# Order of the DMA transpose, tile loads and output stores in the sync engine's second-layer loop

A Trainium2 kernel in raw Bass, reviewed for correctness before it was run.

## The reference

~~~python
import numpy as np
import jax
import jax.numpy as jnp
def _softmax(x, axis=-1):
    return jax.nn.softmax(x, axis=axis)
def _gelu(x):
    return jax.nn.gelu(x, approximate=True)
def _silu(x):
    return jax.nn.silu(x)
def _sigmoid(x):
    return jax.nn.sigmoid(x)
def _layernorm(x, axis=-1, eps=1e-05):
    m = jnp.mean(x, axis=axis, keepdims=True)
    v = jnp.var(x, axis=axis, keepdims=True)
    return (x - m) / jnp.sqrt(v + eps)
def _scatter_add(tgt, idx, src, axis=0):
    return tgt.at[idx].add(src)
def _segment_sum(src, seg, n):
    return jax.ops.segment_sum(src, seg, n)
kernel_name = 'mk_cond_seq_d2_seqx_r4_830f2a'
def setup_inputs(seed: int=0):
    np.random.seed(seed)
    _w = jnp.asarray
    def _rec_inputs():
        import jax
        import jax.numpy as jnp
        _rk = jax.random.key(seed)
        x = 7.22e-05 + 1 * jax.random.normal(jax.random.fold_in(_rk, 1), (8, 512, 256), jnp.float32)
        _lenS = 512 - jax.random.randint(jax.random.fold_in(_rk, 7), (8,), 0, max(1, 512 // 4) + 1, jnp.int32)
        _lenS2 = 512 - jax.random.randint(jax.random.fold_in(_rk, 8), (8,), 0, max(1, 512 // 4) + 1, jnp.int32)
        cond_256 = -0.0209273 + 1.04763 * jax.random.normal(jax.random.fold_in(_rk, 11), (8, 64), jnp.float32)
        return (x, cond_256)
    x, cond_256 = _rec_inputs()
    def _L0_cond_setup():
        import jax, jax.numpy as jnp
        import numpy as np
        from math import sqrt
        D_MODEL = 256
        N_HEADS = 16
        D_T = 64
        D_HID = 4 * D_MODEL
        EPS = 1e-06
        def _rmsnorm(x):
            return x * jax.lax.rsqrt(jnp.mean(x * x, axis=-1, keepdims=True) + EPS)
        def _ada_rmsnorm(x, t, gamma_w, beta_w):
            gamma = (t @ gamma_w.T)[:, None, :]
            beta = (t @ beta_w.T)[:, None, :]
            return gamma * _rmsnorm(x) + beta
        def _attention(x, W_q, W_k, W_v, W_o):
            b, l, dm = x.shape
            d_head = dm // N_HEADS
            scale = sqrt(N_HEADS / dm)
            def split(y):
                return y.reshape(b, l, N_HEADS, d_head).transpose(0, 2, 1, 3)
            q = split(x @ W_q.T)
            k = split(x @ W_k.T)
            v = split(x @ W_v.T)
            attn = jax.nn.softmax(scale * jnp.einsum('bnqd,bnkd->bnqk', q, k), axis=-1)
            o = jnp.einsum('bnqk,bnkd->bnqd', attn, v)
            o = o.transpose(0, 2, 1, 3).reshape(b, l, dm)
            return o @ W_o.T
        def _swiglu(x, gate_w, hidden_w, out_w, out_b):
            return jax.nn.silu(x @ gate_w.T) * (x @ hidden_w.T) @ out_w.T + out_b
        key = jax.random.key(seed)
        ks = jax.random.split(key, 16)
        s = 0.02
        inp = {'x': jax.random.normal(ks[0], (4, 512, D_MODEL), dtype=jnp.float32), 't': jax.random.normal(ks[1], (4, D_T), dtype=jnp.float32), 'attn_gamma_w': jax.random.normal(ks[2], (D_MODEL, D_T), dtype=jnp.float32) * s, 'attn_beta_w': jax.random.normal(ks[3], (D_MODEL, D_T), dtype=jnp.float32) * s, 'W_q': jax.random.normal(ks[4], (D_MODEL, D_MODEL), dtype=jnp.float32) * s, 'W_k': jax.random.normal(ks[5], (D_MODEL, D_MODEL), dtype=jnp.float32) * s, 'W_v': jax.random.normal(ks[6], (D_MODEL, D_MODEL), dtype=jnp.float32) * s, 'W_o': jax.random.normal(ks[7], (D_MODEL, D_MODEL), dtype=jnp.float32) * s, 'attn_alpha_w': jax.random.normal(ks[8], (D_MODEL, D_T), dtype=jnp.float32) * s, 'ffn_gamma_w': jax.random.normal(ks[9], (D_MODEL, D_T), dtype=jnp.float32) * s, 'ffn_beta_w': jax.random.normal(ks[10], (D_MODEL, D_T), dtype=jnp.float32) * s, 'gate_w': jax.random.normal(ks[11], (D_HID, D_MODEL), dtype=jnp.float32) * s, 'hidden_w': jax.random.normal(ks[12], (D_HID, D_MODEL), dtype=jnp.float32) * s, 'out_w': jax.random.normal(ks[13], (D_MODEL, D_HID), dtype=jnp.float32) * s, 'out_b': jnp.zeros((D_MODEL,), dtype=jnp.float32), 'ffn_alpha_w': jax.random.normal(ks[14], (D_MODEL, D_T), dtype=jnp.float32) * s}
        return inp
    _L0_cond_all = _L0_cond_setup()
    _L0_cond_in = {k: v for k, v in _L0_cond_all.items() if k in ('attn_gamma_w', 'attn_beta_w', 'W_q', 'W_k', 'W_v', 'W_o', 'attn_alpha_w', 'ffn_gamma_w', 'ffn_beta_w', 'gate_w', 'hidden_w', 'out_w', 'out_b', 'ffn_alpha_w')}
    del _L0_cond_all
    def _L1_cond_setup():
        import jax, jax.numpy as jnp
        import numpy as np
        EPS = 1e-06
        def act_quant(x):
            scale = 127.0 / jnp.clip(jnp.max(jnp.abs(x), axis=-1, keepdims=True), 1e-05, None)
            return jnp.clip(jnp.round(x * scale), -128.0, 127.0) / scale
        def weight_quant(w):
            scale = 1.0 / jnp.clip(jnp.mean(jnp.abs(w)), 1e-05, None)
            return jnp.clip(jnp.round(w * scale), -1.0, 1.0) / scale
        key = jax.random.key(seed)
        k0, k1, k2, k3, k4 = jax.random.split(key, 5)
        B, S, D, FF, C = (4, 1024, 256, 1024, 64)
        return {'x': jax.random.normal(k0, (B, S, D), jnp.float32), 'cond': jax.random.normal(k1, (B, C), jnp.float32), 'norm_w': jax.random.normal(k2, (D, C), jnp.float32) * 0.02, 'up_w': jax.random.normal(k3, (2 * FF, D), jnp.float32) * 0.02, 'down_w': jax.random.normal(k4, (D, FF), jnp.float32) * 0.02}
    _L1_cond_all = _L1_cond_setup()
    _L1_cond_in = {k: v for k, v in _L1_cond_all.items() if k in ('norm_w', 'up_w', 'down_w')}
    del _L1_cond_all
    return {'x': x, 'cond_256': cond_256, 'L0_cond_attn_gamma_w': _L0_cond_in['attn_gamma_w'], 'L0_cond_attn_beta_w': _L0_cond_in['attn_beta_w'], 'L0_cond_W_q': _L0_cond_in['W_q'], 'L0_cond_W_k': _L0_cond_in['W_k'], 'L0_cond_W_v': _L0_cond_in['W_v'], 'L0_cond_W_o': _L0_cond_in['W_o'], 'L0_cond_attn_alpha_w': _L0_cond_in['attn_alpha_w'], 'L0_cond_ffn_gamma_w': _L0_cond_in['ffn_gamma_w'], 'L0_cond_ffn_beta_w': _L0_cond_in['ffn_beta_w'], 'L0_cond_gate_w': _L0_cond_in['gate_w'], 'L0_cond_hidden_w': _L0_cond_in['hidden_w'], 'L0_cond_out_w': _L0_cond_in['out_w'], 'L0_cond_out_b': _L0_cond_in['out_b'], 'L0_cond_ffn_alpha_w': _L0_cond_in['ffn_alpha_w'], 'L1_cond_norm_w': _L1_cond_in['norm_w'], 'L1_cond_up_w': _L1_cond_in['up_w'], 'L1_cond_down_w': _L1_cond_in['down_w']}
def reference(x, cond_256, L0_cond_attn_gamma_w, L0_cond_attn_beta_w, L0_cond_W_q, L0_cond_W_k, L0_cond_W_v, L0_cond_W_o, L0_cond_attn_alpha_w, L0_cond_ffn_gamma_w, L0_cond_ffn_beta_w, L0_cond_gate_w, L0_cond_hidden_w, L0_cond_out_w, L0_cond_out_b, L0_cond_ffn_alpha_w, L1_cond_norm_w, L1_cond_up_w, L1_cond_down_w):
    import jax
    import jax.numpy as jnp
    def _L0_cond_ref(x, t, attn_gamma_w, attn_beta_w, W_q, W_k, W_v, W_o, attn_alpha_w, ffn_gamma_w, ffn_beta_w, gate_w, hidden_w, out_w, out_b, ffn_alpha_w):
        import jax, jax.numpy as jnp
        import numpy as np
        from math import sqrt
        D_MODEL = 256
        N_HEADS = 16
        D_T = 64
        D_HID = 4 * D_MODEL
        EPS = 1e-06
        def _rmsnorm(x):
            return x * jax.lax.rsqrt(jnp.mean(x * x, axis=-1, keepdims=True) + EPS)
        def _ada_rmsnorm(x, t, gamma_w, beta_w):
            gamma = (t @ gamma_w.T)[:, None, :]
            beta = (t @ beta_w.T)[:, None, :]
            return gamma * _rmsnorm(x) + beta
        def _attention(x, W_q, W_k, W_v, W_o):
            b, l, dm = x.shape
            d_head = dm // N_HEADS
            scale = sqrt(N_HEADS / dm)
            def split(y):
                return y.reshape(b, l, N_HEADS, d_head).transpose(0, 2, 1, 3)
            q = split(x @ W_q.T)
            k = split(x @ W_k.T)
            v = split(x @ W_v.T)
            attn = jax.nn.softmax(scale * jnp.einsum('bnqd,bnkd->bnqk', q, k), axis=-1)
            o = jnp.einsum('bnqk,bnkd->bnqd', attn, v)
            o = o.transpose(0, 2, 1, 3).reshape(b, l, dm)
            return o @ W_o.T
        def _swiglu(x, gate_w, hidden_w, out_w, out_b):
            return jax.nn.silu(x @ gate_w.T) * (x @ hidden_w.T) @ out_w.T + out_b
        a_alpha = (t @ attn_alpha_w.T)[:, None, :]
        x = x + a_alpha * _attention(_ada_rmsnorm(x, t, attn_gamma_w, attn_beta_w), W_q, W_k, W_v, W_o)
        f_alpha = (t @ ffn_alpha_w.T)[:, None, :]
        return x + f_alpha * _swiglu(_ada_rmsnorm(x, t, ffn_gamma_w, ffn_beta_w), gate_w, hidden_w, out_w, out_b)
    def _L1_cond_ref(x, cond, norm_w, up_w, down_w):
        import jax, jax.numpy as jnp
        import numpy as np
        EPS = 1e-06
        def act_quant(x):
            scale = 127.0 / jnp.clip(jnp.max(jnp.abs(x), axis=-1, keepdims=True), 1e-05, None)
            return jnp.clip(jnp.round(x * scale), -128.0, 127.0) / scale
        def weight_quant(w):
            scale = 1.0 / jnp.clip(jnp.mean(jnp.abs(w)), 1e-05, None)
            return jnp.clip(jnp.round(w * scale), -1.0, 1.0) / scale
        scale = cond @ norm_w.T + 1.0
        ms = jnp.mean(x * x, axis=-1, keepdims=True)
        h = x * (scale[:, None, :] * jax.lax.rsqrt(ms + EPS))
        u = h @ up_w.T
        val, gate = jnp.split(u, 2, axis=-1)
        h = val * jax.nn.gelu(gate, approximate=False)
        hq = h + jax.lax.stop_gradient(act_quant(h) - h)
        wq = down_w + jax.lax.stop_gradient(weight_quant(down_w) - down_w)
        y = hq @ wq.T
        return y + x
    x = _L0_cond_ref(x, cond_256, L0_cond_attn_gamma_w, L0_cond_attn_beta_w, L0_cond_W_q, L0_cond_W_k, L0_cond_W_v, L0_cond_W_o, L0_cond_attn_alpha_w, L0_cond_ffn_gamma_w, L0_cond_ffn_beta_w, L0_cond_gate_w, L0_cond_hidden_w, L0_cond_out_w, L0_cond_out_b, L0_cond_ffn_alpha_w)
    x = _L1_cond_ref(x, cond_256, L1_cond_norm_w, L1_cond_up_w, L1_cond_down_w)
    return x
_drawn_inputs = setup_inputs
def setup_inputs(seed=0):
    import zlib
    import numpy as np
    out = dict(_drawn_inputs(seed))
    spreads = {'L0_cond_out_b': (0.0, 0.1)}
    factors = {}
    for name, (base, spread) in spreads.items():
        noise = np.random.default_rng([zlib.crc32(name.encode()), seed]).standard_normal(out[name].shape)
        drawn = base * np.exp(spread * noise) if base else spread * noise
        out[name] = jnp.asarray(drawn.astype(out[name].dtype))
    for name, factor in factors.items():
        out[name] = (out[name] * factor).astype(out[name].dtype)
    return out
~~~

## The kernel before

This version passed the check below.

Parts that the change does not touch are left out, as marked.

~~~python
from contextlib import ExitStack
import concourse.bass as bass
from concourse import mybir
F32 = mybir.dt.float32
F32R = mybir.dt.float32r
F16 = mybir.dt.float16
BF16 = mybir.dt.bfloat16
ALU = mybir.AluOpType
ACT = mybir.ActivationFunctionType
AX_X = mybir.AxisListType.X
P = 128
EPS = 1e-6
QUANT_EPS = 1e-5
ROUND = 12582912.0
def build(nc, x, cond, w, out):
    B, S, D = x.shape
    C = cond.shape[1]
    F = w["gate_w"].shape[0]
    H = 16
    DH = D // H
    SCALE = (H / D) ** 0.5
    KD = D // P
    KF = F // P
    TT = S // P
    HT = P // DH
    NPART = 3
    KROWS = 6 * DH
    VW = 2 * DH
    Q_PARTS = (0, 1, 2, 0, 1, 0)
    K_PARTS = (0, 0, 0, 1, 1, 2)
    NCH = 2 * KF
    HALF = S // 2
    STEPS = 2 * H
    T_SQ1, T_XN1, T_XT1, T_H1, T_HH1, T_HL1 = 1, 2, 3, 4, 5, 5
    T_QK, T_V = (7, 8, 10, 11), (12, 13)
    T_MAX = 18
    GROUP = 4
    T_TURN = [T_MAX + 2 * GROUP * (g + 1) for g in range(H // GROUP)]
    T_ST = T_MAX + 11
    T_PV = T_ST + 2
    T_OT = T_PV + STEPS + 2
    T_OP = (T_OT + 3, T_OT + 4)
    T_SQ2, T_XN2, T_XT2, T_H2, T_HH2, T_HL2 = [T_OT + n for n in (6, 7, 8, 9, 10, 10)]
    T_GH = [T_OT + 13 + n - (n > 5) for n in range(NCH)]
    T_DOWN = [t + 2 for t in T_GH]
    T_BIAS = T_OT + 17
    Z_TERN = 4
    assert T_DOWN[-1] + 1 < 3 * STEPS
    KT = S // P
    NP_BUF = 6
    NG = H // GROUP
    KINDS = ("attn_gamma_w", "attn_beta_w", "ffn_gamma_w", "ffn_beta_w", "norm_w", "attn_alpha_w", "ffn_alpha_w")
    NSC = 5
    with ExitStack() as ctx:
        def sb(name, shape, dt=F32):
            return ctx.enter_context(nc.sbuf_tensor(name, shape, dt))
        def ps(name, shape, dt=F32):
            return ctx.enter_context(nc.psum_tensor(name, shape, dt))
        def sem(name):
            return ctx.enter_context(nc.semaphore(name))
        parts_d = nc.dram_tensor("parts_d", (B, 2, NPART, D, S), BF16).ap()
        v_d = nc.dram_tensor("v_d", (B, P, TT, H, VW), F32).ap()
        shift_d = nc.dram_tensor("shift_d", (B, NPART, H * TT, P), BF16).ap()
        alpha_d = nc.dram_tensor("alpha_d", (B, 3 * D), F32).ap()
        x2_d = nc.dram_tensor("x2_d", (B, S, D), F32).ap()
# ... lines 66 to 97 left out
        hs = [sb(f"hs{i}", [P, KD, S], F32R) for i in range(2)]
        qk3 = sb("qk3", [P, 2, NPART, S], BF16)
        v3 = sb("v3", [P, TT, H, VW])
        qst = sb("qst", [P, H, S], BF16)
        kst = sb("kst", [P, H, S], BF16)
        vst = sb("vst", [P, TT, H, VW])
        negmax = sb("negmax", [P, H, TT])
        shift32 = sb("shift32", [GROUP * TT, P])
        shift3 = sb("shift3", [GROUP * TT, NPART, P], BF16)
        oraw = sb("oraw", [P, S])
        orec = sb("orec", [P, TT, GROUP])
        o = sb("o", [P, TT, D])
        oT = hs
        th = sb("th", [P, 2, HALF])
        ug = sb("ug", [P, 2, HALF])
        xt = [t[:, :, :].rearrange("p n t -> p (n t)") for t in (th, ug)]
        xn_flat = xn[:, :, :].rearrange("p t d -> p (t d)")
        rest = xt + [xn_flat[:, 0:S], xn_flat[:, S:2 * S]]
        a32 = sb("a32", [P, 2, HALF])
        a2 = [sb(f"a2{i}", [P, 2, HALF], F32R) for i in range(2)]
        wdown = vst[:, :, :, :].rearrange("p t h w -> p (t h w)").bitcast(BF16)[:, 0:KF * D].rearrange("p (k n) -> p k n", n=D)
        ge = p32
        hb = [qst[:, 4 * i:4 * i + 4, :].bitcast(F32).rearrange("p a b -> p (a b)") for i in range(2)]
        q32 = [qst[:, 8 + 4 * i:12 + 4 * i, :].bitcast(F32).rearrange("p a b -> p (a b)") for i in range(2)]
        qi = [kst[:, 2 * i:2 * i + 2, :].rearrange("p a b -> p (a b)") for i in range(2)]
        qT = [kst[:, 4 + 2 * i:6 + 2 * i, :].rearrange("p a b -> p (a b)") for i in range(2)]
        qs = sb("qs", [P, TT, 4])
        stage_q = qst[:, :, :].rearrange("p h t -> p (h t)").bitcast(F32)
        stage_k = kst[:, :, :].rearrange("p h t -> p (h t)").bitcast(F32)
        raw_qkvo = stage_q[:, 0:4 * KD * D].rearrange("p (n i) -> p n i", i=D)
        raw_out = stage_q[:, 4 * KD * D:4 * KD * D + KD * F].rearrange("p (n i) -> p n i", i=F)
        raw_gh = stage_k.rearrange("p (n i) -> p n i", i=D)
        raw_up = stage_q.rearrange("p (n i) -> p n i", i=D)
        raw_down = stage_k[:, 0:KD * F]
        tern_t = stage_k[:, KD * F:2 * KD * F]
        tern = tern_t.bitcast(BF16)[:, 0:KD * F]
        core = ps("core", [P, 4, 512])
        smb = [core[:, n, :] for n in range(2)]
        stb = [core[:, 2 + n, :] for n in range(2)]
        core_flat = core[:, :, :].rearrange("p a b -> p (a b)")
        pvb = ps("pvb", [P, 512])
        gen = [ps(f"gen{i}", [P, 512]) for i in range(3)]
        xt_bank = gen[0][:, 0:KD * P]
        down_bank = gen[1][:, 0:D]
        XT_BANK, QK_BANK, V_BANK, OT_BANK, OP_BANK = (2, 0), (0, 1, 1, 2), (0, 2), (0, 1), (1, 2)
        Y_BANK = 2
        wbank = gen + [pvb]
        names = """past raw_ffn_load raw_up_load raw_down_load raw_qkvo_load cond_load ob_load ident_set consts_set cond_t cond_tc cw_t cw_tc
        tab_mm tab_copy row_mm row_copy row_ob alpha_stored kones
        wt_t wt_hi wt_lo cur_set cur2_set
        xa_load xr_load al_load sq1 ms1 rs1 xn1 xt1 h32_1 hh1 hl1
        qk_mm qk_h qk_r qk_m qk_l v_mm v_h parts0_st parts1_st v_st stack0_ld stack1_ld v0_ld v1_ld
        smax_mm smax shift_t shift_c shift_st shift_ld
        st_mm exp_ pv_mm o_raw o_tr o_rec o_norm
        o_t oh ol oproj xt_ x1_ x1b sq2 ms2 rs2 xn2 xt2 h32_2 hh2 hl2
        gh_mm tanh_ u_ a_ ah a_lo y_mm yt x2_ x2_st
        wsum wsum_mm wq_ tern tern_t_ tern_c up_t up_hi up_lo
        x2_ld0 x2_ld1 x2_ld2 x2_ld3 xr_ld0 xr_ld1 xr_ld2 xr_ld3 out_st0 out_st1 out_st2 out_st3
        sq3 ms3 rs3 xn3 xt3 h32_3 hh3 hl3 g_mm v2_mm gelu hmul amax qscale q32_ qclip qi_ q_tc d_mm final
        """.split()
        s = {n: sem(n) for n in names}
        def need(eng, name, per, b, k):
            v = b * per + k
            if isinstance(v, int) and (v <= 0 or b >= B):
                return
            eng.wait_ge(s[name], v)
        def ring(b, m):
            return (b * STEPS + m) % NP_BUF
        def past(eng, b):
            if not isinstance(b, int):
                eng.sem_inc(s["past"], 1)
        def run_pipeline(eng, iteration):
            for i in range(-1, B + 1):
                iteration(i, i >= 1, 0 <= i < B, i + 1 < B)
        def timeline(i, prev, here, prep):
            there = (prep, here, prev)
            def at(z, t):
                return [i + 1 - t // STEPS] if t % STEPS == z and there[t // STEPS] else []
            def stream(z, t0):
                third = next(n for n in range(3) if t0 <= z + n * STEPS < t0 + STEPS)
                return [(i + 1 - third, z + third * STEPS - t0)] if there[third] else []
            return at, stream
        L_SQ3, L_XN3, L_XT3, L_H3, L_HH3 = -3, -2, -2, -1, -1
        L_Q, L_QT, L_DOWN = 0, 1, 2
        def tiles_at(i, prev, here, nxt):
            def at(z, lag):
                n = (z - lag) // TT
                return [(i + n, (z - lag) % TT)] if (here, nxt, prev)[n] else []
            return at
        def groups(raw, rows, kchunks, dst):
            tiles = [(r, k) for k in range(kchunks) for r in range(rows)]
            return [([raw(r, k) for r, k in tiles[4 * g:4 * g + 4]],
                     [t[:, :, :].rearrange("p k n -> p (k n)")[:, 512 * g:512 * g + 512] for t in dst])
                    for g in range(len(tiles) // 4)]
        def cols(raw):
            return lambda r, k: raw[:, r, k * P:(k + 1) * P]
        WG = (groups(cols(raw_qkvo), 3 * KD, KD, wqkv)
              + groups(cols(raw_qkvo[:, 3 * KD:4 * KD, :]), KD, KD, wo)
              + groups(cols(raw_gh), 2 * KF, KD, wgh)
              + groups(cols(raw_out), KD, KF, wout))
        WG_UP = groups(cols(raw_up), 2 * KF, KD, wup)
        block = ctx.enter_context(nc.Block())
        def rows_of(t, b):
            return t[bass.ds(b, 1), :, :].rearrange("o (t p) d -> p (o t) d", p=P)
        @block.sync
        def _(sp):
            def need_sp(name, per, b, k):
                need(sp, name, per, b, k)
                past(sp, b)
            sp.dma_start(condr[:, :], cond).then_inc(s["cond_load"], 16)
            for i, n in enumerate(KINDS):
                sp.dma_start(cw[:, i, :, :], w[n].rearrange("(k p) c -> p k c", p=P)).then_inc(s["cond_load"], 16)
            sp.dma_start(obrow[:, :], w["out_b"].rearrange("(o d) -> o d", o=1).broadcast_to([B, D])).then_inc(s["ob_load"], 16)
            for i, n in enumerate(("W_q", "W_k", "W_v", "W_o")):
                sp.dma_start(raw_qkvo[:, KD * i:KD * i + KD, :], w[n].rearrange("(r p) i -> p r i", p=P)).then_inc(s["raw_qkvo_load"], 16)
            for i, n in enumerate(("gate_w", "hidden_w")):
                sp.dma_start(raw_gh[:, KF * i:KF * i + KF, :], w[n].rearrange("(r p) i -> p r i", p=P)).then_inc(s["raw_ffn_load"], 16)
            sp.dma_start(raw_out, w["out_w"].rearrange("(r p) i -> p r i", p=P)).then_inc(s["raw_ffn_load"], 16)
            sp.wait_ge(s["row_ob"], 1)
            sp.dma_start(alpha_d, arow[:, :]).then_inc(s["alpha_stored"], 16)
            sp.wait_ge(s["alpha_stored"], 16)
            def stack(b, tile):
                for n in range(2):
                    need_sp(f"parts{n}_st", 16 * KD, b, 16 * (tile + 1))
                need_sp("st_mm", 2 * STEPS, b - 1, HT * 4 * (tile + 1))
                for st, which, parts in ((qst, 0, Q_PARTS), (kst, 1, K_PARTS)):
                    for g, part in enumerate(parts):
                        sp.dma_start(st[g * DH:(g + 1) * DH, tile * HT:(tile + 1) * HT, :],
                                     parts_d[bass.ds(b, 1), which, part, tile * P:(tile + 1) * P, :].rearrange("o (h d) t -> d (o h) t", d=DH)).then_inc(s[f"stack{tile}_ld"], 16)
            def v_load(b, tile):
                need_sp("v_st", 16, b, 16)
                need_sp("pv_mm", NG * KT, b - 1, NG * KT // 2 * (tile + 1))
                h0 = tile * HT
                sp.dma_start(vst[:, :, h0:h0 + HT, :],
                             v_d[bass.ds(b, 1), :, :, h0:h0 + HT, :].rearrange("o p t h w -> p (o t) (h w)")).then_inc(s[f"v{tile}_ld"], 16)
            def shift(b, g):
                n0, n1 = g * GROUP * TT, (g + 1) * GROUP * TT
                need_sp("shift_c", 4 * NG, b, 4 * (g + 1))
                sp.dma_start(shift_d[bass.ds(b, 1), :, n0:n1, :].rearrange("o n m t -> m (o n) t"), shift3[:, :, :]).then_inc(s["shift_st"], 16)
                need_sp("shift_st", 16 * (H // GROUP), b, 16 * (g + 1))
                need_sp("st_mm", 2 * STEPS, b - 1, 4 * GROUP * (g + 1))
                sp.dma_start(qst[KROWS:KROWS + NPART, g * GROUP:(g + 1) * GROUP, :],
                             shift_d[bass.ds(b, 1), :, n0:n1, :].rearrange("o n (h j) t -> (o n) h (j t)", h=GROUP)).then_inc(s["shift_ld"], 16)
            def store_parts(b, j):
                need_sp("qk_l", 2 * KD, b, j + 1)
                sp.dma_start(parts_d[bass.ds(b, 1), j % 2, :, (j // 2) * P:(j // 2 + 1) * P, :].rearrange("o n p t -> p (o n) t"),
                             qk3[:, j % 2, :, :]).then_inc(s[f"parts{j % 2}_st"], 16)
            def store_x2(b):
                need_sp("x2_", 2, b, 2)
                sp.dma_start(rows_of(x2_d, b), x1[:, :, :]).then_inc(s["x2_st"], 16)
            def iteration(i, prev, here, prep):
                last, nxt = i - 1, i + 1
                if not here and prev:
                    sp.wait_ge(s["st_mm"], 2 * STEPS * B)
                    sp.dma_start(raw_down.rearrange("p (r i) -> p r i", i=F), w["down_w"].rearrange("(r p) i -> p r i", p=P)).then_inc(s["raw_down_load"], 16)
                    sp.dma_start(raw_up, w["up_w"].rearrange("(r p) i -> p r i", p=P)).then_inc(s["raw_up_load"], 16)
                if prep:
                    need_sp("sq1", TT, nxt, 0)
                    need_sp("xn1", TT, nxt, 0)
                    sp.dma_start(xa[:, :, :], rows_of(x, nxt)).then_inc(s["xa_load"], 16)
                if not isinstance(i, int) or i >= 2:
                    store_x2(i - 2)
                if prev:
                    need_sp("x1_", 2, last, 0)
                    sp.dma_start(xr[:, :, :], rows_of(x, last)).then_inc(s["xr_load"], 16)
                    need_sp("yt", 2, last, 0)
                    need_sp("x1b", 1, last, 0)
                    sp.dma_start(al[:, :], alpha_d[bass.ds(last, 1), :].broadcast_to([P, 3 * D])).then_inc(s["al_load"], 16)
                if here:
                    v_load(i, 1)
                    shift(i, 1)
                if prep:
                    store_parts(nxt, 0)
                    store_parts(nxt, 1)
                if here:
                    shift(i, 2)
                if prep:
                    store_parts(nxt, 2)
                    store_parts(nxt, 3)
                    if isinstance(i, int) and i == -1:
                        sp.wait_ge(s["wt_hi"], len(WG))
                        sp.wait_ge(s["wt_lo"], len(WG))
                    stack(nxt, 0)
                    need_sp("v_h", TT // 2, nxt, TT // 2)
                    sp.dma_start(v_d[bass.ds(nxt, 1), :, :, :, :].rearrange("o p t h w -> p (o t h w)"), v3[:, :, :, :]).then_inc(s["v_st"], 16)
                    v_load(nxt, 0)
                if here:
                    shift(i, 3)
                if prep:
                    shift(nxt, 0)
                    stack(nxt, 1)
                if prev and not here:
                    store_x2(last)
            run_pipeline(sp, iteration)
            sp.wait_ge(s["x2_st"], 16 * B)
            def tile_of(t, b, n):
                return t[bass.ds(b, 1), n * P:(n + 1) * P, :].rearrange("o p d -> p (o d)")
            def iteration_b(i, *there):
                at = tiles_at(i, *there)
                for z in range(TT):
                    for b, t in at(z, L_SQ3):
                        need_sp("xn3", TT, b, t + 1 - TT)
                        sp.dma_start(xa[:, t, :], tile_of(x2_d, b, t)).then_inc(s[f"x2_ld{t}"], 16)
                    for b, t in at(z, L_DOWN):
                        need_sp("final", TT, b, t + 1)
                        sp.dma_start(tile_of(out, b, t), x1[:, t, :]).then_inc(s[f"out_st{t}"], 16)
                    for b, t in at(z, L_QT):
                        need_sp("qi_", TT, b, t + 1)
                        need_sp("d_mm", TT, b, t - 1)
                        sp.dma_start_transpose(qT[t % 2].rearrange("p (j t) -> p j t", t=P), qi[t % 2]).then_inc(s["q_tc"], 16)
                    for b, t in at(z, 0):
                        need_sp("final", TT, b, t + 1 - TT)
                        sp.dma_start(xr[:, t, :], tile_of(x2_d, b, t)).then_inc(s[f"xr_ld{t}"], 16)
            run_pipeline(sp, iteration_b)
            for t in range(TT):
                sp.wait_ge(s[f"out_st{t}"], 16 * B)
        @block.gpsimd
        def _(pool):
            pool.memset(ident[:, :], 0.0).then_inc(s["ident_set"], 1)
            pool.memset(ident_bf[:, :], 0.0).then_inc(s["ident_set"], 1)
            pool.wait_ge(s["ident_set"], 2)
            for m in (ident, ident_bf):
                pool.affine_select(out=m[:, :], in_=m[:, :], compare_op=ALU.not_equal, fill=1.0, base=0,
                                   pattern=[[-1, P]], channel_multiplier=1).then_inc(s["ident_set"], 1)
            pool.memset(ones[:, :], 1.0).then_inc(s["consts_set"], 1)
            pool.memset(half_pow[:, :], -0.5).then_inc(s["consts_set"], 1)
            pool.memset(v3[:, :, :, DH:VW], 1.0).then_inc(s["consts_set"], 1)
            pool.wait_ge(s["consts_set"], 3)
            def rstd(b, i):
                need(pool, f"sq{i}", TT, b, TT)
                past(pool, b)
                st = stat[:, i % 2]
                pool.tensor_scalar(st[:, 1, :], st[:, 0, :], 1.0 / D, EPS, ALU.mult, ALU.add).then_inc(s[f"ms{i}"], 1)
                need(pool, f"ms{i}", 1, b, 1)
                pool.tensor_tensor(st[:, 2, :], st[:, 1, :], half_pow[:, :], ALU.pow).then_inc(s[f"rs{i}"], 1)
            def h_lo(b, i, h):
                for k in range(KD):
                    need(pool, f"hh{i}", KD, b, k + 1)
                    pool.tensor_tensor(h[1][:, k, :], h32[:, k, :], h[0][:, k, :].bitcast(F32), ALU.subtract).then_inc(s[f"hl{i}"], 1)
            def qk_parts(b, j):
                need(pool, "qk_m", 2 * KD, b, j + 1)
                pool.tensor_tensor(qk3[:, j % 2, 2, :], rest[j], qk3[:, j % 2, 1, :], ALU.subtract).then_inc(s["qk_l"], 1)
            def bias(b):
                need(pool, "xn2", TT, b, TT)
                need(pool, "al_load", 16, b, 16)
                pool.tensor_tensor(x1[:, :, :], x1[:, :, :], al[:, 2 * D:3 * D].unsqueeze(1).broadcast_to([P, TT, D]), ALU.add).then_inc(s["x1b"], 1)
            def a_low(b, n):
                need(pool, "ah", NCH, b, n + 1)
                need(pool, "y_mm", NCH, b, n - 1)
                pool.tensor_tensor(a2[1][:, n % 2, :], a32[:, n % 2, :], a2[0][:, n % 2, :].bitcast(F32), ALU.subtract).then_inc(s["a_lo"], 1)
            def iteration(i, *there):
                at, stream = timeline(i, *there)
                for z in range(STEPS):
                    for b in at(z, T_SQ1):
                        rstd(b, 1)
                    for b in at(z, T_SQ2):
                        rstd(b, 2)
                    for n, t in enumerate(T_GH):
                        for b in at(z, t + 1):
                            a_low(b, n)
                    for b in at(z, T_HL1):
                        h_lo(b, 1, hp)
                    for b in at(z, T_HL2):
                        h_lo(b, 2, hs)
                    for j, t in enumerate(T_QK):
                        for b in at(z, t + 2):
                            qk_parts(b, j)
                    if isinstance(i, int) and i == -1 and z == T_V[1] + 3:
                        pool.wait_ge(s["wt_lo"], len(WG))
                        pool.wait_ge(s["qk_l"], 2 * KD)
                        pool.memset(kst[KROWS:KROWS + NPART, :, :], 1.0).then_inc(s["kones"], 1)
                        pool.wait_ge(s["kones"], 1)
                    for b in at(z, T_BIAS):
                        bias(b)
            run_pipeline(pool, iteration)
            def rstd_b(b, t):
                need(pool, "sq3", TT, b, t + 1)
                past(pool, b)
                pool.tensor_scalar(stat[:, 0, 1, t:t + 1], stat[:, 0, 0, t:t + 1], 1.0 / D, EPS, ALU.mult, ALU.add).then_inc(s["ms3"], 1)
                need(pool, "ms3", TT, b, t + 1)
                pool.tensor_tensor(stat[:, 0, 2, t:t + 1], stat[:, 0, 1, t:t + 1], half_pow[:, 0:1], ALU.pow).then_inc(s["rs3"], 1)
            def h_lo_b(b, t):
                need(pool, "hh3", TT, b, t + 1)
                a = slice(t * P, (t + 1) * P)
                pool.tensor_tensor(hs[1][:, :, a], h32[:, :, a], hs[0][:, :, a].bitcast(F32), ALU.subtract).then_inc(s["hl3"], 1)
            def integers(b, t):
                need(pool, "q32_", TT, b, t + 1)
                need(pool, "q_tc", 16 * TT, b, 16 * (t - 1))
                pool.tensor_scalar(q32[t % 2], q32[t % 2], ROUND + 127.0, ROUND - 128.0, ALU.min, ALU.max).then_inc(s["qclip"], 1)
                need(pool, "qclip", TT, b, t + 1)
                pool.tensor_scalar(qi[t % 2], q32[t % 2], -ROUND, 1.0, ALU.add, ALU.mult).then_inc(s["qi_"], 1)
            def iteration_b(i, *there):
                at = tiles_at(i, *there)
                for z in range(TT):
                    for b, t in at(z, L_SQ3):
                        rstd_b(b, t)
                    for b, t in at(z, L_HH3):
                        h_lo_b(b, t)
                    for b, t in at(z, L_Q):
                        integers(b, t)
            run_pipeline(pool, iteration_b)
        @block.scalar
        def _(act):
            def split_hi(gs, t_sem, hi_sem, lo_sem):
                for g, (_, dst) in enumerate(gs):
                    act.wait_ge(s[t_sem], g + 1)
                    act.copy(dst[0], wbank[g % 4][:, :]).then_inc(s[hi_sem], 1)
            split_hi(WG, "wt_t", "wt_hi", "wt_lo")
            def squares(b, i, src):
                for t in range(TT):
                    act.activation(xn[:, t, :], src[:, t, :], ACT.Square, accum_out=stat[:, i % 2, 0, t:t + 1]).then_inc(s[f"sq{i}"], 1)
            def h_hi(b, i, h):
                for k in range(KD):
                    need(act, f"h32_{i}", KD, b, k + 1)
                    act.copy(h[0][:, k, :], h32[:, k, :]).then_inc(s[f"hh{i}"], 1)
            def exp(b, m):
                for k in range(2):
                    need(act, "st_mm", 2 * STEPS, b, 2 * m + k + 1)
                    if k == 0:
                        need(act, "pv_mm", NG * KT, b, (m - NP_BUF) // 2 + 1)
                    act.activation(p32[:, ring(b, m), k * S:(k + 1) * S], stb[k], ACT.Exp, scale=SCALE).then_inc(s["exp_"], 1)
            def o_out(b, g):
                need(act, "pv_mm", NG * KT, b, KT * (g + 1))
                need(act, "o_tr", NG, b, g)
                act.copy(oraw[:, :], pvb[:, :]).then_inc(s["o_raw"], 1)
            def tanh(b, n):
                need(act, "gh_mm", NCH, b, n + 1)
                if n == 0:
                    need(act, "qk_l", 2 * KD, b + 2, 2)
                need(act, "u_", NCH, b, n - 1)
                act.activation(th[:, n % 2, :], gen[n % 2][:, 0:HALF], ACT.Tanh, scale=0.5).then_inc(s["tanh_"], 1)
            def a_high(b, n):
                need(act, "a_", NCH, b, n + 1)
                need(act, "y_mm", NCH, b, n - 1)
                act.copy(a2[0][:, n % 2, :], a32[:, n % 2, :]).then_inc(s["ah"], 1)
            def qk_high(b, j):
                need(act, "qk_mm", 2 * KD, b, j + 1)
                need(act, f"parts{j % 2}_st", 16 * KD, b, 16 * (j // 2))
                act.copy(qk3[:, j % 2, 0, :], gen[QK_BANK[j]][:, :]).then_inc(s["qk_h"], 1)
            def v_high(b, j):
                need(act, "v_mm", TT // 2, b, j + 1)
                need(act, "v_st", 16, b, 0)
                act.copy(v3[:, 2 * j:2 * j + 2, :, 0:DH], gen[V_BANK[j]][:, :].rearrange("p (t h d) -> p t h d", t=2, h=H)).then_inc(s["v_h"], 1)
            def qk_middle(b, j):
                need(act, "qk_r", 2 * KD, b, j + 1)
                act.copy(qk3[:, j % 2, 1, :], rest[j]).then_inc(s["qk_m"], 1)
            def o_high(b):
                need(act, "gh_mm", NCH, b, 0)
                for k in range(KD):
                    need(act, "o_t", KD, b, k + 1)
                    act.copy(hs[0][:, k, :], gen[OT_BANK[k]][:, :]).then_inc(s["oh"], 1)
            def iteration(i, *there):
                at, stream = timeline(i, *there)
                for z in range(STEPS):
                    for b, m in stream(z, T_PV + 1):
                        if m % (2 * KT) == 2 * KT - 1:
                            o_out(b, m // (2 * KT))
                    for j, t in enumerate(T_QK):
                        for b in at(z, t + 1):
                            qk_high(b, j)
                    for j, t in enumerate(T_V):
                        for b in at(z, t + 1):
                            v_high(b, j)
                    for n, t in enumerate(T_GH):
                        for b in at(z, t + 1):
                            tanh(b, n)
                    for b, m in stream(z, T_ST):
                        exp(b, m)
                    for j, t in enumerate(T_QK):
                        for b in at(z, t + 2):
                            qk_middle(b, j)
                    for b in at(z, T_OT + 1):
                        o_high(b)
                    for b in at(z, T_SQ1):
                        need(act, "xa_load", 16, b, 16)
                        need(act, "qk_l", 2 * KD, b, 0)
                        need(act, "xt2", KD, b - 3, KD)
                        squares(b, 1, xa)
                    for b in at(z, T_HH1):
                        need(act, "v_mm", TT // 2, b, 0)
                        h_hi(b, 1, hp)
                    for b in at(z, T_SQ2):
                        need(act, "x1_", 2, b, 2)
                        need(act, "xt1", KD, b + 2, KD)
                        squares(b, 2, x1)
                    for b in at(z, T_HH2):
                        h_hi(b, 2, hs)
                    for n, t in enumerate(T_GH):
                        for b in at(z, t + 1):
                            a_high(b, n)
            run_pipeline(act, iteration)
            split_hi(WG_UP, "up_t", "up_hi", "up_lo")
            def iteration_b(i, *there):
                at = tiles_at(i, *there)
                for z in range(TT):
                    for b, t in at(z, L_HH3):
                        need(act, "h32_3", KD * TT, b, KD * (t + 1))
                        need(act, "v2_mm", 2 * TT, b, 2 * (t + 1 - TT))
                        a = slice(t * P, (t + 1) * P)
                        act.copy(hs[0][:, :, a], h32[:, :, a]).then_inc(s["hh3"], 1)
                    for b, t in at(z, L_SQ3):
                        need(act, f"x2_ld{t}", 16, b, 16)
                        need(act, "xt3", TT, b, t + 1 - TT)
                        act.activation(xn[:, t, :], xa[:, t, :], ACT.Square, accum_out=stat[:, 0, 0, t:t + 1]).then_inc(s["sq3"], 1)
                    for b, t in at(z, 0):
                        for c in range(2):
                            need(act, "g_mm", 2 * TT, b, 2 * t + c + 1)
                            need(act, "hmul", 2 * TT, b, 2 * t + c - 1)
                            act.activation(ge[:, c, 0:S], smb[c], ACT.Gelu).then_inc(s["gelu"], 1)
            run_pipeline(act, iteration_b)
        @block.vector
        def _(dve):
# ... lines 510 to 679 left out
            def quantise(b, t):
# ... lines 681 to 688 left out
                need(dve, "qscale", 3 * TT, b, 3 * t + 3)
                need(dve, "qi_", TT, b, t - 1)
                dve.tensor_scalar(q32[t % 2], hb[t % 2], q[2], ROUND, ALU.mult, ALU.add).then_inc(s["q32_"], 1)
            def finish(b, t):
                need(dve, "d_mm", TT, b, t + 1)
                need(dve, f"xr_ld{t}", 16, b, 16)
                need(dve, f"out_st{t}", 16, b, 0)
# ... lines 696 to 714 left out
        def _(pe):
# ... lines 716 to 929 left out
            def down(b, t):
                need(pe, "q_tc", 16 * TT, b, 16 * (t + 1))
                need(pe, "final", TT, b, t)
                for j in range(KF):
                    last = pe.matmul(down_bank, qT[t % 2][:, j * P:(j + 1) * P], wdown[:, j, :], start=(j == 0), stop=(j == KF - 1))
                last.then_inc(s["d_mm"], 1)
            def iteration_b(i, *there):
                at = tiles_at(i, *there)
# ... lines 938 to 950 left out
_INS = ["x", "cond_256"] + ["L0_cond_" + n for n in _L0] + ["L1_cond_" + n for n in _L1]
def kernel(**inputs):
# ... lines 953 to 957 left out
    for name in _INS:
        a = _np.ascontiguousarray(inputs[name])
        arrays[f"in_{name}_dram"] = a
        aps[name] = nc.dram_tensor(f"in_{name}_dram", a.shape, mybir.dt.from_np(a.dtype), kind="ExternalInput").ap()
    out = nc.dram_tensor("out_dram", arrays["in_x_dram"].shape, F32, kind="ExternalOutput").ap()
# ... lines 963 to 967 left out
~~~

## The change

In the second layer the sync engine serves four DMA streams per tile step: the load of `x2_d` for the norm, the output store, the transpose of the quantised activations, and the residual load. The change issues `dma_start_transpose` at the head of each step. It then goes out as soon as `qi_` is ready, without queueing behind the store's wait on `final`. The aim is to bring the transposed operand to the tensor engine sooner, so the down projection is held up less. The waits and increments of each transfer stay as they were.

~~~diff
--- before.py
+++ after.py
@@ -294,18 +294,18 @@
                 return t[bass.ds(b, 1), n * P:(n + 1) * P, :].rearrange("o p d -> p (o d)")
             def iteration_b(i, *there):
                 at = tiles_at(i, *there)
                 for z in range(TT):
+                    for b, t in at(z, L_QT):
+                        need_sp("qi_", TT, b, t + 1)
+                        need_sp("d_mm", TT, b, t - 1)
+                        sp.dma_start_transpose(qT[t % 2].rearrange("p (j t) -> p j t", t=P), qi[t % 2]).then_inc(s["q_tc"], 16)
                     for b, t in at(z, L_SQ3):
                         need_sp("xn3", TT, b, t + 1 - TT)
                         sp.dma_start(xa[:, t, :], tile_of(x2_d, b, t)).then_inc(s[f"x2_ld{t}"], 16)
                     for b, t in at(z, L_DOWN):
                         need_sp("final", TT, b, t + 1)
                         sp.dma_start(tile_of(out, b, t), x1[:, t, :]).then_inc(s[f"out_st{t}"], 16)
-                    for b, t in at(z, L_QT):
-                        need_sp("qi_", TT, b, t + 1)
-                        need_sp("d_mm", TT, b, t - 1)
-                        sp.dma_start_transpose(qT[t % 2].rearrange("p (j t) -> p j t", t=P), qi[t % 2]).then_inc(s["q_tc"], 16)
                     for b, t in at(z, 0):
                         need_sp("final", TT, b, t + 1 - TT)
                         sp.dma_start(xr[:, t, :], tile_of(x2_d, b, t)).then_inc(s[f"xr_ld{t}"], 16)
             run_pipeline(sp, iteration_b)
~~~

## The check

The check is the build for the chip, then a run in the instruction-level simulator with its race detector on. The run must end, and the outputs must be finite and agree with the reference within bounds. The ways it can end:

A. it passes
B. a data race: two accesses to the same memory (SBUF, PSUM or DRAM) that nothing orders, a PSUM bank conflict among them
C. a semaphore race: a wait that different increments can meet, or an increment or clear that is not ordered with a wait and can change what the wait sees
D. deadlock or hang: instructions wait on each other for ever, whether the build finds the cycle, the simulator stops, or the run times out
E. NaN or inf turns up in an output or on the way
F. wrong values: finite, but they differ from the reference by more than the check allows
G. a read of memory that was never written or still holds another tile's data, or an access out of bounds
H. the build refuses the kernel: no space, an operand or instruction that the hardware rules do not allow, or a check of the builder such as low-precision accumulation
I. the chip stops the program with an error

## The review, before the run

Number the tiles globally, T = 4b + t, and the steps s = 4i + z. At step s, SP handles the transpose of tile s-1 (`L_QT` = 1), the x2 load of s+3, the store of s-2 and the xr load of s. Only the order inside the step changes. No wait or increment is removed, so what matters is what the old order implied without a line of its own.

**Deadlock.** Transpose s-1 waits for `qi_` ≥ s and `d_mm` ≥ s-2.
- Pool produces that `qi_` in its step s-1. Before it, Pool needs `sq3` of tile s+2, whose load SP issued at step s-1.
- `down` of tile s-3 needs the transpose that SP issued at step s-2.
- Nothing up to step s-1 needs an SP transfer of step s. There is no cycle, including the lead-in at i = -1 and the drain at i = B.

**qi buffers.** Pool writes `qi[t % 2]` and the transpose reads it after `need_sp("qi_", TT, b, t + 1)`. Pool rewrites the buffer two tiles later, behind `need(pool, "q_tc", 16 * TT, b, 16 * (t - 1))`. The buffer distance is right if the count can be trusted.

**qT buffers.** The transpose overwrites `qT[t % 2]` after `need_sp("d_mm", TT, b, t - 1)`, which means `down` of T-2 has finished. This wait is direct and survives the move.

**First use of the kst bytes.** `qi` and `qT` lie over `raw_down`. The shown lines suggest that its ternary preparation ends on DVE before `q32_` of tile 0, and `qi_` ≥ 1 follows from that. The move does not weaken this.

**xa, xr, x1.** Each transfer keeps its wait (`xn3`, `final`), and each tile slot has its own semaphore: `x2_ld{t}`, `xr_ld{t}`, `out_st{t}`. Safe.

**q_tc: the least trusted place.** All transposes add 16 to one semaphore. PE waits at an intermediate value for every tile: `need(pe, "q_tc", 16 * TT, b, 16 * (t + 1))`. Such a wait is sound only if transpose T+1 cannot be issued before transpose T has completed.

The old order gave that without saying so. At step s the store waited for `final` of tile s-2. `finish` waits for `d_mm` of s-2, and `down` of s-2 waits for `q_tc` ≥ 16(s-1). Transpose s-1 came after that chain, so only one transpose was ever in flight.

In the new order, take s = 1 and s = 2:
- At s = 1 SP issues transpose 0, then the load of tile 4 (`xn3` ≥ 1) and the xr load of tile 1. There is no store yet.
- At s = 2 SP goes straight to transpose 1. Its `d_mm` value is 0, so that wait is skipped, and it waits only for `qi_` ≥ 2.
- Pool's `integers` for tile 1 has a `q_tc` value of 0, also skipped. It then depends on `q32_`, `hmul`, `gelu` and `g_mm` of tile 1, none of which needs `q_tc` ≥ 16.
- In the steady state, `qi_` for s-1 implies transposes only up to s-3, and the store at step s-1 likewise. Transpose s-2 stays unordered against transpose s-1.

Two transposes can therefore be in flight on one counter. PE's wait at 16 for tile 0 can be met by a mixture of increments from transposes 0 and 1, and the same holds for Pool's wait. The Trainium skill's "DMA: Bandwidth & Descriptors" page says that a DMA's 16 counts arrive from engines finishing independently. It also says that a wait on a semaphore shared by two DMAs in flight can pass early, and that issuing on one queue does not order completion. The kernel's per-tile semaphores for its other overlapping streams follow that rule; `q_tc` does not.

Simulated timing may keep the transposes apart and leave the values right, but a detector working from ordering should still report the semaphore. The left-out PE and DVE loops could close the gap if `down` ran a step earlier than `L_DOWN` says.

**Shapes, dtypes, numerics.** The transpose call is unchanged, and so is the arithmetic.

Chances: A 15%, B 7%, C 73%, D 2%, E 0.5%, F 1%, G 0.5%, H 0.5%, I 0.5%.

Forecast: C

## The result

The version failed with a semaphore race.

~~~text
SemaphoreRace: SP (I-931) increments semaphore 226:q_tc from 464 to 480 and is not ordered after PE (I-16467)'s wait for it >= 464, which can be met by SP (I-924) (incremented it to 464) and also by this update: on hardware the wait may pass after either.
~~~

## The repair

A later version passed the same check. Against the failing version:

~~~diff
--- before.py
+++ after.py
@@ -147,19 +147,19 @@
         wt_t wt_hi wt_lo cur_set cur2_set
         xa_load xr_load al_load sq1 ms1 rs1 xn1 xt1 h32_1 hh1 hl1
         qk_mm qk_h qk_r qk_m qk_l v_mm v_h parts0_st parts1_st v_st stack0_ld stack1_ld v0_ld v1_ld
         smax_mm smax shift_t shift_c shift_st shift_ld
         st_mm exp_ pv_mm o_raw o_tr o_rec o_norm
         o_t oh ol oproj xt_ x1_ x1b sq2 ms2 rs2 xn2 xt2 h32_2 hh2 hl2
         gh_mm tanh_ u_ a_ ah a_lo y_mm yt x2_ x2_st
         wsum wsum_mm wq_ tern tern_t_ tern_c up_t up_hi up_lo
         x2_ld0 x2_ld1 x2_ld2 x2_ld3 xr_ld0 xr_ld1 xr_ld2 xr_ld3 out_st0 out_st1 out_st2 out_st3
-        sq3 ms3 rs3 xn3 xt3 h32_3 hh3 hl3 g_mm v2_mm gelu hmul amax qscale q32_ qclip qi_ q_tc d_mm final
+        sq3 ms3 rs3 xn3 xt3 h32_3 hh3 hl3 g_mm v2_mm gelu hmul amax qscale q32_ qclip qi_ q_tc0 q_tc1 d_mm final
         """.split()
         s = {n: sem(n) for n in names}
         def need(eng, name, per, b, k):
             v = b * per + k
             if isinstance(v, int) and (v <= 0 or b >= B):
                 return
             eng.wait_ge(s[name], v)
         def ring(b, m):
             return (b * STEPS + m) % NP_BUF
@@ -292,19 +292,19 @@
             sp.wait_ge(s["x2_st"], 16 * B)
             def tile_of(t, b, n):
                 return t[bass.ds(b, 1), n * P:(n + 1) * P, :].rearrange("o p d -> p (o d)")
             def iteration_b(i, *there):
                 at = tiles_at(i, *there)
                 for z in range(TT):
                     for b, t in at(z, L_QT):
                         need_sp("qi_", TT, b, t + 1)
                         need_sp("d_mm", TT, b, t - 1)
-                        sp.dma_start_transpose(qT[t % 2].rearrange("p (j t) -> p j t", t=P), qi[t % 2]).then_inc(s["q_tc"], 16)
+                        sp.dma_start_transpose(qT[t % 2].rearrange("p (j t) -> p j t", t=P), qi[t % 2]).then_inc(s[f"q_tc{t % 2}"], 16)
                     for b, t in at(z, L_SQ3):
                         need_sp("xn3", TT, b, t + 1 - TT)
                         sp.dma_start(xa[:, t, :], tile_of(x2_d, b, t)).then_inc(s[f"x2_ld{t}"], 16)
                     for b, t in at(z, L_DOWN):
                         need_sp("final", TT, b, t + 1)
                         sp.dma_start(tile_of(out, b, t), x1[:, t, :]).then_inc(s[f"out_st{t}"], 16)
                     for b, t in at(z, 0):
                         need_sp("final", TT, b, t + 1 - TT)
                         sp.dma_start(xr[:, t, :], tile_of(x2_d, b, t)).then_inc(s[f"xr_ld{t}"], 16)
@@ -376,19 +376,19 @@
                 pool.tensor_scalar(stat[:, 0, 1, t:t + 1], stat[:, 0, 0, t:t + 1], 1.0 / D, EPS, ALU.mult, ALU.add).then_inc(s["ms3"], 1)
                 need(pool, "ms3", TT, b, t + 1)
                 pool.tensor_tensor(stat[:, 0, 2, t:t + 1], stat[:, 0, 1, t:t + 1], half_pow[:, 0:1], ALU.pow).then_inc(s["rs3"], 1)
             def h_lo_b(b, t):
                 need(pool, "hh3", TT, b, t + 1)
                 a = slice(t * P, (t + 1) * P)
                 pool.tensor_tensor(hs[1][:, :, a], h32[:, :, a], hs[0][:, :, a].bitcast(F32), ALU.subtract).then_inc(s["hl3"], 1)
             def integers(b, t):
                 need(pool, "q32_", TT, b, t + 1)
-                need(pool, "q_tc", 16 * TT, b, 16 * (t - 1))
+                need(pool, f"q_tc{t % 2}", 16 * TT // 2, b, 16 * (t // 2))
                 pool.tensor_scalar(q32[t % 2], q32[t % 2], ROUND + 127.0, ROUND - 128.0, ALU.min, ALU.max).then_inc(s["qclip"], 1)
                 need(pool, "qclip", TT, b, t + 1)
                 pool.tensor_scalar(qi[t % 2], q32[t % 2], -ROUND, 1.0, ALU.add, ALU.mult).then_inc(s["qi_"], 1)
             def iteration_b(i, *there):
                 at = tiles_at(i, *there)
                 for z in range(TT):
                     for b, t in at(z, L_SQ3):
                         rstd_b(b, t)
                     for b, t in at(z, L_HH3):
@@ -922,19 +922,19 @@
                     last = pe.transpose(xt_bank[:, k * P:(k + 1) * P], xn[:, t, k * P:(k + 1) * P], ident[:, :])
                 last.then_inc(s["xt3"], 1)
             def unit(b, t, c):
                 if c == 0:
                     need(pe, "hl3", TT, b, t + 1)
                 for bank, first, sem_, free in ((smb[c], F, "g_mm", "gelu"), (stb[c], 0, "v2_mm", "hmul")):
                     need(pe, free, 2 * TT, b, 2 * t + c - 1)
                     exact(bank, [(col(hs, k, t * P, P), col(wup, k, first + c * S, S)) for k in range(KD)]).then_inc(s[sem_], 1)
             def down(b, t):
-                need(pe, "q_tc", 16 * TT, b, 16 * (t + 1))
+                need(pe, f"q_tc{t % 2}", 16 * TT // 2, b, 16 * (t // 2 + 1))
                 need(pe, "final", TT, b, t)
                 for j in range(KF):
                     last = pe.matmul(down_bank, qT[t % 2][:, j * P:(j + 1) * P], wdown[:, j, :], start=(j == 0), stop=(j == KF - 1))
                 last.then_inc(s["d_mm"], 1)
             def iteration_b(i, *there):
                 at = tiles_at(i, *there)
                 for z in range(TT):
                     for b, t in at(z, 0):
                         unit(b, t, 0)
~~~

## Why

The fault is in the new order of the sync engine's second-layer loop, together with one shared counter. Every transpose ends in `.then_inc(s["q_tc"], 16)`. PE waits at an intermediate value for each tile: `need(pe, "q_tc", 16 * TT, b, 16 * (t + 1))`. That wait shows that the tile's transpose has landed only if the next transpose cannot add to `q_tc` before all increments of the earlier ones are in.

**The old order.** With T = 4b + t and step s = 4i + z, step s stored tile s-2, behind `need_sp("final", TT, b, t + 1)`, and then issued transpose s-1. `finish` on DVE waits with `need(dve, "d_mm", TT, b, t + 1)`, and `down` signals `d_mm` only after its `q_tc` wait. So PE's wait for transpose s-2 always came before transpose s-1. The move put the transpose ahead of that store and cut the chain.

**The message in numbers.** 464 = 7·64 + 16·(0 + 1), which is PE's wait for b = 7, t = 0, tile 28. 480 is the count after transpose 29, the transpose of step 30 (i = 7, z = 2). That transpose waits for:
- `qi_` ≥ 30. Pool's own `q_tc` wait for tile 29 is 7·64 + 0 = 448, which covers transposes up to tile 27.
- `d_mm` ≥ 7·4 + 0 = 28, which covers `down` up to tile 27.

In step 29 the store needed `final` ≥ 28 and the residual load `final` ≥ 26. None of these needs `down` of tile 28. I-931 is therefore not ordered after PE's wait.

The instruction numbers agree. After transpose 28 come a wait and a store, a wait and a residual load, then two waits and transpose 29: seven instructions, from I-924 to I-931. No `x2_d` load lies between, since tile 32 does not exist.

**Which pair is reported.** By the lines shown, earlier pairs also lack an order between PE's wait and the next transpose, yet the message names 28/29. Step 29 is the first step without an `x2_d` load between two transposes. Before that, Pool's `rstd_b` of tile s+2 precedes `integers` of tile s-1. It depends on a load issued on SP behind transpose s-2. The checker may credit that path. Nothing shown confirms it, and lines left out of the DVE and PE loops could matter.

**The repair.** It splits the counter into `q_tc0` and `q_tc1` and keeps the new issue order. Four places belong together: the names, SP's increment, Pool's wait and PE's wait.
- PE's wait for tile 28 becomes `q_tc0` ≥ 7·32 + 16 = 240. Transpose 29 adds to `q_tc1` and cannot meet it.
- The next addition to `q_tc0` is transpose 30, which waits for `d_mm` ≥ 29. That is `down` of tile 28, which follows PE's wait.
- Pool's wait for tile 29 becomes `q_tc1` ≥ 224. The next addition there is transpose 29 itself, which follows Pool's `qi_`.

This cures the fault: each wait now has one set of increments that can meet it, ordered by waits that were already in the code. No line of the repair is unrelated. Restoring the old order would also remove the fault, as the version before the change passed.

The evidence does not settle whether the two transposes overlapped in simulated time, or whether any value would have been wrong.

## On a chip

It could do harm: the Trainium skill's "DMA: Bandwidth & Descriptors" page says a DMA's 16 counts come from engines that finish independently, and that with two DMAs in flight on one semaphore a wait can pass before the first has fully landed. PE could then read a partly written `qT[0]` and give wrong sums without an error. This rests on that page and the code; no chip run is shown, and whether transposes 28 and 29 would overlap in time is not settled.

## The review in hindsight

The review named the cause and the right letter. The deciding step was to ask what the old order had guaranteed without a line of its own: the store's `final` wait led through `d_mm` to PE's `q_tc` wait, so "only one transpose was ever in flight". It then checked the remaining waits of the transpose one by one and found none that reaches `down` of the tile before.

One flaw is real. Its worked example is tiles 0 and 1, and it treats every step alike: "Transpose s-2 stays unordered against transpose s-1". The run reports tiles 28 and 29. The review had itself noted, under deadlock, that Pool "needs `sq3` of tile s+2, whose load SP issued at step s-1". It did not ask whether that path bears on the order of the transposes, nor that it is missing once tile s+2 passes 31. Working the trip at i = 7 separately would have given the first pair without that path, and the values 464 and 480. The steady-state argument does cover that pair, so the forecast stands.

## What to carry to other kernels

When a DMA is moved ahead of another transfer's wait, write down what that wait ordered for the moved DMA, including through other engines. If the DMAs of a stream share one counter and a consumer waits at values in between, check that each DMA is issued after every consumer's wait for the DMA before it, or cannot be issued before that DMA has completed; otherwise give each slot in flight its own semaphore, as the repair does, and make the same check for each slot. Work the last trips with numbers too, because loads that end there may take orderings with them.
